# Start-up reordering of the projection loads and products, and a reworked final iteration that splits the last pair's expansion and context evacuation between two engines

A Trainium2 kernel in raw Bass, reviewed for correctness before it was run.

## The reference

~~~python
import numpy as np
import jax
import jax.numpy as jnp
def _softmax(x, axis=-1):
    return jax.nn.softmax(x, axis=axis)
def _gelu(x):
    return jax.nn.gelu(x, approximate=True)
def _silu(x):
    return jax.nn.silu(x)
def _sigmoid(x):
    return jax.nn.sigmoid(x)
def _layernorm(x, axis=-1, eps=1e-05):
    m = jnp.mean(x, axis=axis, keepdims=True)
    v = jnp.var(x, axis=axis, keepdims=True)
    return (x - m) / jnp.sqrt(v + eps)
def _scatter_add(tgt, idx, src, axis=0):
    return tgt.at[idx].add(src)
def _segment_sum(src, seg, n):
    return jax.ops.segment_sum(src, seg, n)
kernel_name = 'mk_rec_standalone_d1_rec_r8_dde62c'
def setup_inputs(seed: int=0):
    np.random.seed(seed)
    _w = jnp.asarray
    def _rec_inputs():
        import jax
        import jax.numpy as jnp
        _rk = jax.random.key(seed)
        r_target_item = -9.80646e-05 + 1.00041 * jax.random.normal(jax.random.fold_in(_rk, 1), (2048, 128), jnp.float32)
        r_history_sequence = -9.97791e-05 + 0.999858 * jax.random.normal(jax.random.fold_in(_rk, 2), (2048, 200, 128), jnp.float32)
        r_mask = jax.random.randint(jax.random.fold_in(_rk, 3), (2048, 200), 0, 2, jnp.int32)
        return (r_target_item, r_history_sequence, r_mask)
    r_target_item, r_history_sequence, r_mask = _rec_inputs()
    def _L0_rec_setup():
        import jax, jax.numpy as jnp
        import numpy as np
        B, S, D = (512, 200, 128)
        A, H = (128, 4)
        HD = A // H
        SCALE = HD ** 0.5
        NEG = -1000000000.0
        key = jax.random.key(seed)
        ks = jax.random.split(key, 7)
        return {'target_item': jax.random.normal(ks[0], (B, D), dtype=jnp.float32), 'history_sequence': jax.random.normal(ks[1], (B, S, D), dtype=jnp.float32), 'mask': jax.random.randint(ks[2], (B, S), 0, 2, dtype=jnp.int32), 'W_q': jax.random.normal(ks[3], (D, A), dtype=jnp.float32) / np.sqrt(D), 'W_k': jax.random.normal(ks[4], (D, A), dtype=jnp.float32) / np.sqrt(D), 'W_v': jax.random.normal(ks[5], (D, A), dtype=jnp.float32) / np.sqrt(D), 'W_o': jax.random.normal(ks[6], (A, D), dtype=jnp.float32) / np.sqrt(A)}
    _L0_rec_all = _L0_rec_setup()
    _L0_rec_in = {k: v for k, v in _L0_rec_all.items() if k in ('W_q', 'W_k', 'W_v', 'W_o')}
    del _L0_rec_all
    return {'r_target_item': r_target_item, 'r_history_sequence': r_history_sequence, 'r_mask': r_mask, 'L0_rec_W_q': _L0_rec_in['W_q'], 'L0_rec_W_k': _L0_rec_in['W_k'], 'L0_rec_W_v': _L0_rec_in['W_v'], 'L0_rec_W_o': _L0_rec_in['W_o']}
def reference(r_target_item, r_history_sequence, r_mask, L0_rec_W_q, L0_rec_W_k, L0_rec_W_v, L0_rec_W_o):
    import jax
    import jax.numpy as jnp
    def _L0_rec_ref(target_item, history_sequence, mask, W_q, W_k, W_v, W_o):
        import jax, jax.numpy as jnp
        import numpy as np
        B, S, D = (512, 200, 128)
        A, H = (128, 4)
        HD = A // H
        SCALE = HD ** 0.5
        NEG = -1000000000.0
        b = target_item.shape[0]
        q = (target_item @ W_q).reshape(b, H, HD)
        k = (history_sequence @ W_k).reshape(b, S, H, HD)
        v = (history_sequence @ W_v).reshape(b, S, H, HD)
        scores = jnp.einsum('bhd,bshd->bhs', q, k) / SCALE
        scores = jnp.where(mask[:, None, :] == 0, NEG, scores)
        attn = jax.nn.softmax(scores, axis=-1)
        out = jnp.einsum('bhs,bshd->bhd', attn, v).reshape(b, A)
        return out @ W_o
    y = _L0_rec_ref(r_target_item, r_history_sequence, r_mask, L0_rec_W_q, L0_rec_W_k, L0_rec_W_v, L0_rec_W_o)
    return y
_drawn_inputs = setup_inputs
def setup_inputs(seed=0):
    import zlib
    import numpy as np
    out = dict(_drawn_inputs(seed))
    spreads = {}
    factors = {}
    for name, (base, spread) in spreads.items():
        noise = np.random.default_rng([zlib.crc32(name.encode()), seed]).standard_normal(out[name].shape)
        drawn = base * np.exp(spread * noise) if base else spread * noise
        out[name] = jnp.asarray(drawn.astype(out[name].dtype))
    for name, factor in factors.items():
        out[name] = (out[name] * factor).astype(out[name].dtype)
    return out
~~~

## The kernel before

This version passed the check below.

~~~python
from contextlib import ExitStack
import concourse.bass as bass
from concourse import mybir
ALU = mybir.AluOpType
ACT = mybir.ActivationFunctionType
AX = mybir.AxisListType
F32 = mybir.dt.float32
I32 = mybir.dt.int32
def target_attention(nc, target_t, history, mask, w_q_t, w_k_t, w_v_t, w_o, out):
    B, S, D = history.shape
    P = 128
    H = 4
    HD = D // H
    Q = 32
    T = 25
    J = S // T
    A = 4
    B4 = 4
    GROUP = A * B4
    PAIR = 2 * GROUP
    NP = B // PAIR
    RING = 3
    SLOTS = 2 * RING
    ROUND = RING * PAIR
    NR = (NP + RING - 1) // RING
    BLOCKS = 3
    PIECES = ((0, 4), (4, 12), (12, T))
    SIGNAL = (0, 0, 1)
    TQ = 7
    BIG = 3e38
    INV_SCALE = float(HD) ** -0.5
    LOOPS = (NP - 1) // RING
    IDLE = (24, 36)
    WARM = 3
    CHUNKS = ((P, 640), (640, 1152), (1152, 1664), (1664, B))
    assert D == P and GROUP * J == P and S == T * J and NP == RING * LOOPS + 1
    history_v = history.rearrange("b (j t) d -> (b j) t d", t=T)
    with ExitStack() as ctx:
        def sb(name, shape, dt=F32):
            return ctx.enter_context(nc.sbuf_tensor(name, shape, dt))
        def ps(name, shape):
            return ctx.enter_context(nc.psum_tensor(name, shape, F32))
        def sem(name):
            return ctx.enter_context(nc.semaphore(name))
        hist = [sb(f"hist{n}", [P, T, D]) for n in range(SLOTS)]
        blocks = [sb(f"blocks{n}", [P, T, 4, Q]) for n in range(BLOCKS)]
        u_pad = [sb(f"u_pad{n}", [P, 2, B4, 4, Q]) for n in range(RING)]
        p_pad = sb("p_pad", [P, T, 2, Q])
        mask_sb = [sb(f"mask{n}", [P, S], I32) for n in range(RING)]
        neg_score = [sb(f"neg_score{n}", [P, S]) for n in range(2)]
        bias = [sb(f"bias{n}", [P, S]) for n in range(2)]
        neg_max = sb("neg_max", [P, 1])
        probs = [sb(f"probs{n}", [P, S]) for n in range(2)]
        probs_t = sb("probs_t", [P, TQ, Q])
        row_sum = [sb(f"row_sum{n}", [P, 1]) for n in range(2)]
        inv_sum = sb("inv_sum", [P, 1])
        weights = sb("weights", [P, TQ * Q])
        ctx_sb = sb("ctx_sb", [P, 2, D])
        ctx_t = sb("ctx_t", [P, H, ROUND])
        out_sb = sb("out_sb", [ROUND, D])
        last_sb = sb("last_sb", [Q, D])
        x_t = sb("x_t", [P, NR * ROUND])
        u_sb = sb("u_sb", [P, H, B])
        w_in = sb("w_in", [P, 4, P])
        w_qk = sb("w_qk", [P, H, P])
        w_vo = sb("w_vo", [P, H, P])
        ident = sb("ident", [P, P])
        own = sb("own", [P, 8])
        place_sel = sb("place_sel", [P, 4, 2, B4, J])
        par_sel = sb("par_sel", [P, 2, Q])
        ps_s = [ps(f"ps_s{n}", [P, 512]) for n in range(RING)]
        ps_c = [ps(f"ps_c{n}", [P, 512]) for n in range(2)]
        ps_p = ps("ps_p", [P, 512])
        ps_u = ps("ps_u", [P, 512])
        ps_y = ps("ps_y", [P, 512])
        qk_loaded = sem("qk_loaded")
        vo_loaded = sem("vo_loaded")
        x_loaded = sem("x_loaded")
        near_loaded = sem("near_loaded")
        far_loaded = sem("far_loaded")
        x_zero = sem("x_zero")
        hist_loaded = [[sem(f"hist_loaded{n}_{h}") for h in range(SIGNAL[-1] + 1)] for n in range(SLOTS)]
        mask_loaded = [sem(f"mask_loaded{n}") for n in range(RING)]
        out_stored = sem("out_stored")
        ident_zero = sem("ident_zero")
        ident_ready = sem("ident_ready")
        u_pad_zero = sem("u_pad_zero")
        weights_zero = sem("weights_zero")
        inv_ready = sem("inv_ready")
        weighted = sem("weighted")
        own_ready = sem("own_ready")
        sel_ready = sem("sel_ready")
        w_qk_done = sem("w_qk_done")
        w_qk_copied = sem("w_qk_copied")
        w_vo_done = sem("w_vo_done")
        w_vo_copied = sem("w_vo_copied")
        u_done = sem("u_done")
        u_copied = sem("u_copied")
        half_done = sem("half_done")
        half_copied = sem("half_copied")
        u_pad_ready = sem("u_pad_ready")
        turned = sem("turned")
        scores_done = sem("scores_done")
        bias_ready = sem("bias_ready")
        max_ready = sem("max_ready")
        exp_done = sem("exp_done")
        probs_turned = sem("probs_turned")
        placed = sem("placed")
        expanded = sem("expanded")
        ctx_done = sem("ctx_done")
        ctx_copied = sem("ctx_copied")
        ctx_t_done = sem("ctx_t_done")
        ctx_t_copied = sem("ctx_t_copied")
        y_done = sem("y_done")
        y_copied = sem("y_copied")
        block = ctx.enter_context(nc.Block())
        def wait(eng, semaphore, count):
            if not isinstance(count, int) or count > 0:
                eng.wait_ge(semaphore, count)
        def rows_of(rnd):
            return min(ROUND, B - rnd * ROUND)
        @block.sync
        def _(sp):
            sp.dma_start(w_in[:, 0, :], w_q_t).then_inc(qk_loaded, 16)
            def load_mask(p):
                wait(sp, bias_ready, p - RING + 1)
                rows = mask[p * Q:(p + 1) * Q, :]
                sp.dma_start(mask_sb[p % RING][:, :],
                             rows.unsqueeze(1).broadcast_to([Q, H, S])).then_inc(mask_loaded[p % RING], 16)
            for p in range(NP):
                for h, (t0, t1) in enumerate(PIECES):
                    for i in range(2):
                        g = 2 * p + i
                        wait(sp, ctx_done, len(PIECES) * (p - RING) + h + 1)
                        sp.dma_start(
                            hist[g % SLOTS][:, t0:t1, :], history_v[g * P:(g + 1) * P, t0:t1, :],
                        ).then_inc(hist_loaded[g % SLOTS][SIGNAL[h]], 16)
                    if p == 0 and h == len(PIECES) - 2:
                        sp.dma_start(x_t[:, P:1152], target_t[:, P:1152]).then_inc(near_loaded, 16)
                if p == 0:
                    load_mask(0)
                    sp.dma_start(x_t[:, 1152:B], target_t[:, 1152:B]).then_inc(far_loaded, 16)
                if p + 1 < NP:
                    load_mask(p + 1)
            sp.wait_ge(out_stored, 16 * NR)
        @block.gpsimd
        def _(pool):
            pool.memset(ident[:, :], 0.0).then_inc(ident_zero, 1)
            pool.wait_ge(ident_zero, 1)
            pool.affine_select(out=ident[:, :], in_=ident[:, :], compare_op=ALU.not_equal, fill=1.0,
                               base=0, pattern=[[-1, P]], channel_multiplier=1).then_inc(ident_ready, 1)
            for pad in u_pad:
                pool.memset(pad[:, :, :, :, :], 0.0).then_inc(u_pad_zero, 1)
            pool.memset(weights[:, :], 0.0).then_inc(weights_zero, 1)
            pool.memset(ctx_sb[:, :, :], 0.0).then_inc(ctx_copied, 2)
            pool.memset(ctx_t[:, :, :], 0.0).then_inc(ctx_t_copied, 1)
            pool.memset(x_t[:, B:NR * ROUND], 0.0).then_inc(x_zero, 1)
            pool.wait_ge(ident_ready, 1)
            for l in range(2):
                pool.tensor_copy(place_sel[:, :, l], ident[:, :].rearrange("p (b x j) -> p x b j", b=B4, x=4),
                                 ).then_inc(sel_ready, 1)
            shares = ident[:, :].rearrange("p (i e r) -> p e i r", i=2, e=2)
            pool.tensor_tensor(par_sel[:, :, :], shares[:, 0], shares[:, 1], ALU.add).then_inc(sel_ready, 1)
            pool.wait_ge(u_pad_zero, RING)
            def spread(p):
                pool.wait_ge(u_copied, p // RING + 1)
                if p >= 4:
                    pool.wait_ge(half_copied, 2 * (1 + (p - 4) // 16))
                wait(pool, scores_done, 2 * (p - RING) + 2)
                source = u_sb[:, :, p * PAIR:(p + 1) * PAIR].rearrange("p h (i a b) -> p a i b h", i=2, a=A)
                for k in range(4):
                    wait(pool, u_pad_ready, 16 * p + 4 * k)
                    for a in range(A):
                        c = (a + k) % 4
                        pad = u_pad[p % RING][Q * a:Q * a + Q, 0, 0, c, H * a:H * a + H]
                        to = bass.AP(pad.tensor, pad.offset,
                                     [list(pad.ap[0]), [16 * Q + 16, 2], [4 * Q, B4], [1, H]])
                        pool.tensor_copy(to, source[Q * c:Q * c + Q, a]).then_inc(u_pad_ready, 1)
            def mask_bias(p):
                pool.wait_ge(mask_loaded[p % RING], 16 * (p // RING + 1))
                pool.tensor_scalar(bias[p % 2][:, :], mask_sb[p % RING][:, :], 0.0, BIG,
                                   ALU.is_equal, ALU.mult).then_inc(bias_ready, 1)
            pool.wait_ge(sel_ready, 3)
            spread(0)
            pool.wait_ge(u_pad_ready, 16)
            mask_bias(0)
            pool.wait_ge(bias_ready, 1)
            spread(1)
            pool.wait_ge(u_pad_ready, 32)
            mask_bias(1)
            for p in range(NP):
                if p + 2 < NP:
                    pool.wait_ge(bias_ready, p + 2)
                    spread(p + 2)
                    pool.wait_ge(u_pad_ready, 16 * p + 48)
                    pool.wait_ge(max_ready, p + 1)
                    mask_bias(p + 2)
                if p % RING == 2 and p > RING:
                    r = p // RING - 1
                    pool.wait_ge(y_copied, r + 1)
                    pool.dma_start(out[r * ROUND:(r + 1) * ROUND, :], out_sb[:, :]).then_inc(out_stored, 16)
            pool.wait_ge(y_copied, NR - 1)
            pool.dma_start(out[(NR - 2) * ROUND:(NR - 1) * ROUND, :], out_sb[:, :]).then_inc(out_stored, 16)
            pool.wait_ge(y_copied, NR)
            pool.dma_start(out[(NR - 1) * ROUND:B, :], last_sb[:, :]).then_inc(out_stored, 16)
        @block.tensor
        def _(pe):
            def combine(r):
                pe.wait_ge(u_copied, r)
                for h in (2, 3):
                    mm = pe.matmul(ps_u[:, h * ROUND:(h + 1) * ROUND], w_qk[:, h, :], x_t[:, bass.ds(r * ROUND, ROUND)],
                                   start=True, stop=True)
                mm.then_inc(u_done, 1)
            def combine_half(k):
                n0, n1 = CHUNKS[k]
                for h in range(2):
                    n = 2 * k + h
                    if 2 <= n < 6:
                        pe.wait_ge(half_copied, n - 1)
                    pe.matmul(of_half[n][:, 0:n1 - n0], w_qk[:, h, :], x_t[:, n0:n1],
                              start=True, stop=True).then_inc(half_done, 1)
            def scores(p, ring, i, released=None):
                pe.wait_ge(turned, 5 * p + i + 4)
                if i == 0:
                    pe.wait_ge(u_pad_ready, 16 * p + 16)
                slot = (2 * ring + i) % BLOCKS
                for c in range(4):
                    for b in range(B4):
                        if released is not None and c == 3 and b == B4 - 1:
                            pe.wait_ge(expanded, released)
                        mm = pe.matmul(
                            ps_s[ring][Q * b:Q * b + Q, 0:S].rearrange("p (t j) -> p t j", j=J),
                            u_pad[ring][:, i, b, c, :],
                            blocks[slot][:, :, c, J * b:J * b + J],
                            start=(i == 0 and c == 0), stop=(i == 1 and c == 3),
                        )
                mm.then_inc(scores_done, 1)
            def place(q):
                pe.wait_ge(probs_turned, q + 1)
                for x in range(4):
                    for alpha in range(2):
                        mm = pe.matmul(
                            ps_p[64 * alpha:64 * alpha + 64, 0:4 * TQ * 16].rearrange(
                                "p (q x i r) -> p x q i r", q=TQ, x=4, i=2)[:, x],
                            place_sel[:, x].rearrange("p l b j -> p (l b j)"),
                            probs_t[:, :, :].rearrange("p q (i l r) -> p l q i r", i=2, l=2)[:, alpha],
                            start=True, stop=True,
                        )
                mm.then_inc(placed, 1)
            def context(ring, piece):
                t0, t1 = PIECES[piece]
                for t in range(t0, t1, 2):
                    for alpha in range(2):
                        rows = slice(64 * alpha, 64 * alpha + 64)
                        for i in range(2):
                            for par in range(min(2, t1 - t)):
                                at = Q * (2 * i + par)
                                mm = pe.matmul(
                                    ps_c[alpha][at:at + Q, 0:D],
                                    p_pad[rows, t + par, i, :],
                                    hist[2 * ring + i][rows, t + par, :],
                                    start=(t == 0), stop=(t + par + 2 >= T),
                                )
                mm.then_inc(ctx_done, 1)
            def turn_context():
                for alpha in range(2):
                    mm = pe.matmul(ps_y[:, 64 * alpha:64 * alpha + 64], ctx_sb[:, alpha, :],
                                   par_sel[:, :, :].rearrange("p i r -> p (i r)"), start=True, stop=True)
                mm.then_inc(ctx_t_done, 1)
            def outputs(q):
                pe.wait_ge(ctx_t_copied, q + 1)
                for h in range(H):
                    mm = pe.matmul(ps_u[0:ROUND, H * ROUND:H * ROUND + D], ctx_t[:, h, :], w_vo[:, h, :],
                                   start=(h == 0), stop=(h == H - 1))
                mm.then_inc(y_done, 1)
            def idle(count):
                for _ in range(count):
                    pe.matmul(ps_p[0:Q, 0:Q], ident[:, 0:Q], ident[:, 0:Q], start=True, stop=True)
            def step(q, ring, r):
                after = (ring + 1) % RING
                place(q)
                pe.wait_ge(ctx_copied, 2 * q + 2)
                turn_context()
                if ring == 0:
                    combine(r + 1)
                if ring == 1:
                    outputs(q - 1)
                scores(q + 1, after, 0)
                scores(q + 1, after, 1, q + 1)
                for piece in range(len(PIECES)):
                    context(ring, piece)
            of_head = (ps_s[0], ps_s[1], ps_s[2], ps_c[0])
            of_half = (ps_y, ps_p, ps_y, ps_p, ps_y, ps_p, ps_c[0], ps_c[1])
            pe.wait_ge(qk_loaded, 32)
            for h in range(H):
                rows = slice(h * HD, (h + 1) * HD)
                pe.matmul(of_head[h][:, 0:P], w_in[rows, 0, :], w_in[rows, 1, :],
                          start=True, stop=True).then_inc(w_qk_done, 1)
            pe.wait_ge(ident_ready, 1)
            idle(IDLE[0])
            pe.wait_ge(w_qk_copied, 4)
            pe.wait_ge(x_loaded, 16)
            for h in range(H):
                mm = pe.matmul(ps_u[:, h * P:(h + 1) * P], w_qk[:, h, :], x_t[:, 0:P], start=True, stop=True)
            mm.then_inc(u_done, 1)
            idle(IDLE[1])
            pe.wait_ge(near_loaded, 16)
            combine_half(0)
            pe.wait_ge(vo_loaded, 32)
            for h in range(H):
                rows = slice(h * HD, (h + 1) * HD)
                pe.matmul(of_head[h][:, P:2 * P], w_in[rows, 2, :], w_in[rows, 3, :],
                          start=True, stop=True).then_inc(w_vo_done, 1)
            pe.wait_ge(w_vo_copied, 4)
            pe.wait_ge(sel_ready, 3)
            pe.wait_ge(x_zero, 1)
            combine_half(1)
            pe.wait_ge(far_loaded, 16)
            combine_half(2)
            scores(0, 0, 0)
            scores(0, 0, 1)
            pe.wait_ge(half_copied, 6)
            combine_half(3)
            with pe.Fori(0, LOOPS) as r:
                step(3 * r, 0, r)
                step(3 * r + 1, 1, r)
                step(3 * r + 2, 2, r)
            place(NP - 1)
            pe.wait_ge(ctx_copied, 2 * NP)
            turn_context()
            pe.wait_ge(ctx_t_copied, NP - 1)
            for _ in range(4 * WARM):
                pe.transpose(ps_s[1][:, 0:P], ident[:, :], ident[:, :])
            pe.wait_ge(expanded, NP)
            for piece in range(len(PIECES)):
                context(0, piece)
            outputs(NP - 1)
            pe.wait_ge(ctx_copied, 2 * NP + 2)
            turn_context()
            pe.wait_ge(ctx_t_copied, NP + 1)
            for h in range(H):
                mm = pe.matmul(ps_p[0:Q, 0:D], ctx_t[:, h, 0:Q], w_vo[:, h, :], start=(h == 0), stop=(h == H - 1))
            mm.then_inc(y_done, 1)
        @block.scalar
        def _(act):
            act.dma_start(w_in[:, 1, :], w_k_t).then_inc(qk_loaded, 16)
            act.dma_start(x_t[:, 0:P], target_t[:, 0:P]).then_inc(x_loaded, 16)
            for n, w in ((2, w_v_t), (3, w_o)):
                act.dma_start(w_in[:, n, :], w).then_inc(vo_loaded, 16)
            def copy_combined(r):
                act.wait_ge(u_done, r + 1)
                n0, n1 = r * ROUND, min(B, (r + 1) * ROUND)
                act.copy(u_sb[:, 2:4, n0:n1],
                         ps_u[:, 0:H * ROUND].rearrange("p (h n) -> p h n", h=H)[:, 2:4, 0:n1 - n0]).then_inc(u_copied, 1)
            def copy_half(k):
                n0, n1 = CHUNKS[k]
                for h in range(2):
                    n = 2 * k + h
                    act.wait_ge(half_done, n + 1)
                    act.copy(u_sb[:, h, n0:n1], of_half[n][:, 0:n1 - n0]).then_inc(half_copied, 1)
            def exponent(p):
                act.wait_ge(max_ready, p + 1)
                act.activation(probs[p % 2][:, :], neg_score[p % 2][:, :], ACT.Exp, bias=neg_max[:, 0:1],
                               scale=-1.0, accum_out=row_sum[p % 2][:, 0:1]).then_inc(exp_done, 1)
            def normalise(p):
                act.wait_ge(inv_ready, p + 1)
                if p == 0:
                    act.wait_ge(weights_zero, 1)
                wait(act, probs_turned, p)
                act.activation(weights[:, 0:S], probs[p % 2][:, :], ACT.Copy,
                               scale=inv_sum[:, 0:1]).then_inc(weighted, 1)
            def expand(p):
                act.wait_ge(placed, p + 1)
                act.wait_ge(own_ready, 1)
                wait(act, ctx_done, len(PIECES) * p)
                source = ps_p[:, 0:T * 16].rearrange("p (n l h) -> p l n h", l=2, h=H)
                for k in range(8):
                    op = act.activation(
                        p_pad[:, :, :, H * k:H * k + H].rearrange("p t i h -> p (t i) h"),
                        source[:, k // 4], ACT.Copy, scale=own[:, k:k + 1])
                op.then_inc(expanded, 1)
            def finish(p):
                act.wait_ge(ctx_done, len(PIECES) * (p + 1))
                act.wait_ge(ctx_t_done, p + 1)
                for alpha in range(2):
                    act.copy(ctx_sb[:, alpha, :], ps_c[alpha][:, 0:D]).then_inc(ctx_copied, 1)
            def copy_context(p):
                act.wait_ge(ctx_t_done, p + 2)
                act.wait_ge(y_done, p // RING + 1)
                at = (p % RING) * PAIR
                act.copy(
                    ctx_t[:, :, at:at + PAIR].rearrange("p h (i l n) -> p i l n h", i=2, l=2),
                    ps_y[:, 0:P].rearrange("p (l i n h) -> p i l n h", l=2, i=2, h=H),
                ).then_inc(ctx_t_copied, 1)
            def store(r):
                act.wait_ge(y_done, r + 2)
                wait(act, out_stored, 16 * r)
                act.copy(out_sb[:, :], ps_u[0:ROUND, H * ROUND:H * ROUND + D]).then_inc(y_copied, 1)
            of_head = (ps_s[0], ps_s[1], ps_s[2], ps_c[0])
            of_half = (ps_y, ps_p, ps_y, ps_p, ps_y, ps_p, ps_c[0], ps_c[1])
            for h in range(H):
                act.wait_ge(w_qk_done, h + 1)
                act.mul(w_qk[:, h, :], of_head[h][:, 0:P], -INV_SCALE).then_inc(w_qk_copied, 1)
            act.wait_ge(u_done, 1)
            act.copy(u_sb[:, :, 0:P], ps_u[:, :].rearrange("p (h n) -> p h n", h=H)).then_inc(u_copied, 1)
            copy_half(0)
            for h in range(H):
                act.wait_ge(w_vo_done, h + 1)
                act.copy(w_vo[:, h, :], of_head[h][:, P:2 * P]).then_inc(w_vo_copied, 1)
            copy_half(1)
            copy_half(2)
            for q in range(NP):
                exponent(q)
                normalise(q)
                if q == 0:
                    copy_half(3)
                if q >= 1:
                    finish(q - 1)
                expand(q)
                if q >= 1:
                    copy_context(q - 1)
                r = q // RING
                if q % RING == 0 and r + 1 < NR:
                    copy_combined(r + 1)
                if q % RING == 1 and r >= 1:
                    store(r - 1)
            finish(NP - 1)
            copy_context(NP - 1)
            store(NR - 2)
            act.wait_ge(y_done, NR + 1)
            act.copy(last_sb[:, :], ps_p[0:Q, 0:D]).then_inc(y_copied, 1)
        @block.vector
        def _(dve):
            dve.wait_ge(ident_ready, 1)
            dve.tensor_reduce(own[:, :], ident[:, :].rearrange("p (l k j) -> p k l j", l=2, k=8),
                              AX.XY, ALU.add).then_inc(own_ready, 1)
            def turn(p, i, half, t0=None, t1=None):
                g = 2 * p + i
                if t0 is None:
                    t0, t1 = ((0, 12), (12, T))[half]
                dve.wait_ge(hist_loaded[g % SLOTS][half], 16 * SIGNAL.count(half) * (g // SLOTS + 1))
                wait(dve, scores_done, g - BLOCKS + 1)
                dve.transpose(
                    blocks[g % BLOCKS][:, t0:t1].rearrange("p t c k -> p (t c k)"),
                    hist[g % SLOTS][:, t0:t1, :].rearrange("p t d -> p (t d)"),
                ).then_inc(turned, 1)
            def maximum(p):
                dve.wait_ge(scores_done, 2 * p + 2)
                dve.wait_ge(bias_ready, p + 1)
                wait(dve, exp_done, p)
                dve.tensor_tensor_reduce(out=neg_score[p % 2][:, :], in0=ps_s[p % RING][:, 0:S],
                                         in1=bias[p % 2][:, :], scale=1.0, scalar=BIG, op0=ALU.add, op1=ALU.min,
                                         accum_out=neg_max[:, 0:1]).then_inc(max_ready, 1)
            def reciprocal(p):
                dve.wait_ge(exp_done, p + 1)
                wait(dve, weighted, p)
                dve.reciprocal(inv_sum[:, :], row_sum[p % 2][:, :]).then_inc(inv_ready, 1)
            def turn_probs(p):
                dve.wait_ge(weighted, p + 1)
                wait(dve, placed, p)
                dve.transpose(probs_t[:, :, :].rearrange("p q r -> p (q r)"), weights[:, :]).then_inc(probs_turned, 1)
            for p in range(NP + 1):
                if p < NP:
                    turn(p, 0, 0)
                if p >= 1:
                    maximum(p - 1)
                if p < NP:
                    turn(p, 1, 0, 0, 6)
                if p >= 1:
                    reciprocal(p - 1)
                if p < NP:
                    turn(p, 1, 0, 6, 12)
                if p >= 1:
                    turn_probs(p - 1)
                if p < NP:
                    turn(p, 0, 1)
                    turn(p, 1, 1)
_INS = ["r_target_item", "r_history_sequence", "r_mask",
        "L0_rec_W_q", "L0_rec_W_k", "L0_rec_W_v", "L0_rec_W_o"]
def kernel(**inputs):
    import numpy as np
    import concourse.bacc as bacc
    from concourse.bass_utils import run_bass_kernel_spmd
    nc = bacc.Bacc("TRN2", target_bir_lowering=False, num_devices=1)
    arrays, args = {}, []
    for name in _INS:
        a = np.asarray(inputs[name])
        if name == "r_mask":
            a = a.reshape(-1, 2, 4, 4, 8, 25).transpose(0, 3, 1, 2, 5, 4).reshape(-1, 200)
        if name in ("r_target_item", "L0_rec_W_q", "L0_rec_W_k", "L0_rec_W_v"):
            a = a.T
        a = np.ascontiguousarray(a)
        arrays[name] = a
        args.append(nc.dram_tensor(name, a.shape, mybir.dt.from_np(a.dtype), kind="ExternalInput").ap())
    out = nc.dram_tensor("out", arrays["r_target_item"].shape[::-1], F32, kind="ExternalOutput").ap()
    target_attention(nc, *args, out)
    return run_bass_kernel_spmd(nc, [arrays], core_ids=[0]).results[0]["out"]
~~~

## The change

The change shortens both ends of the attention pipeline. At the start, SP's part of the target load is cut into three pieces, and the second combined-projection chunk runs before the value/output weight product, so the tensor engine waits less. At the end, the last pair's probabilities are placed in two PSUM banks, so ScalarE and VectorE each expand half of them, and the two engines then evacuate one context bank each. The last pair's turned context goes into spare space in `w_in`, so it need not wait for the previous round's output product to finish reading `ctx_t`.

~~~diff
--- before.py
+++ after.py
@@ -30,9 +30,9 @@
     BIG = 3e38
     INV_SCALE = float(HD) ** -0.5
     LOOPS = (NP - 1) // RING
     IDLE = (24, 36)
-    WARM = 3
+    WARM = 2
     CHUNKS = ((P, 640), (640, 1152), (1152, 1664), (1664, B))
     assert D == P and GROUP * J == P and S == T * J and NP == RING * LOOPS + 1
     history_v = history.rearrange("b (j t) d -> (b j) t d", t=T)
     with ExitStack() as ctx:
@@ -67,17 +67,20 @@
         ident = sb("ident", [P, P])
         own = sb("own", [P, 8])
         place_sel = sb("place_sel", [P, 4, 2, B4, J])
         par_sel = sb("par_sel", [P, 2, Q])
+        last_t = w_in[:, :, 0:Q]
         ps_s = [ps(f"ps_s{n}", [P, 512]) for n in range(RING)]
         ps_c = [ps(f"ps_c{n}", [P, 512]) for n in range(2)]
         ps_p = ps("ps_p", [P, 512])
+        of_last = (ps_p, ps_s[2])
         ps_u = ps("ps_u", [P, 512])
         ps_y = ps("ps_y", [P, 512])
         qk_loaded = sem("qk_loaded")
         vo_loaded = sem("vo_loaded")
         x_loaded = sem("x_loaded")
         near_loaded = sem("near_loaded")
+        mid_loaded = sem("mid_loaded")
         far_loaded = sem("far_loaded")
         x_zero = sem("x_zero")
         hist_loaded = [[sem(f"hist_loaded{n}_{h}") for h in range(SIGNAL[-1] + 1)] for n in range(SLOTS)]
         mask_loaded = [sem(f"mask_loaded{n}") for n in range(RING)]
@@ -107,8 +110,9 @@
         probs_turned = sem("probs_turned")
         placed = sem("placed")
         expanded = sem("expanded")
         ctx_done = sem("ctx_done")
+        half_expanded = sem("half_expanded")
         ctx_copied = sem("ctx_copied")
         ctx_t_done = sem("ctx_t_done")
         ctx_t_copied = sem("ctx_t_copied")
         y_done = sem("y_done")
@@ -134,13 +138,15 @@
                         wait(sp, ctx_done, len(PIECES) * (p - RING) + h + 1)
                         sp.dma_start(
                             hist[g % SLOTS][:, t0:t1, :], history_v[g * P:(g + 1) * P, t0:t1, :],
                         ).then_inc(hist_loaded[g % SLOTS][SIGNAL[h]], 16)
-                    if p == 0 and h == len(PIECES) - 2:
+                    if p == 0 and h == 0:
                         sp.dma_start(x_t[:, P:1152], target_t[:, P:1152]).then_inc(near_loaded, 16)
+                    if p == 0 and h == 1:
+                        sp.dma_start(x_t[:, 1152:1664], target_t[:, 1152:1664]).then_inc(mid_loaded, 16)
                 if p == 0:
                     load_mask(0)
-                    sp.dma_start(x_t[:, 1152:B], target_t[:, 1152:B]).then_inc(far_loaded, 16)
+                    sp.dma_start(x_t[:, 1664:B], target_t[:, 1664:B]).then_inc(far_loaded, 16)
                 if p + 1 < NP:
                     load_mask(p + 1)
             sp.wait_ge(out_stored, 16 * NR)
         @block.gpsimd
@@ -305,42 +311,55 @@
             mm.then_inc(u_done, 1)
             idle(IDLE[1])
             pe.wait_ge(near_loaded, 16)
             combine_half(0)
+            combine_half(1)
             pe.wait_ge(vo_loaded, 32)
             for h in range(H):
                 rows = slice(h * HD, (h + 1) * HD)
                 pe.matmul(of_head[h][:, P:2 * P], w_in[rows, 2, :], w_in[rows, 3, :],
                           start=True, stop=True).then_inc(w_vo_done, 1)
+            pe.wait_ge(mid_loaded, 16)
+            combine_half(2)
             pe.wait_ge(w_vo_copied, 4)
             pe.wait_ge(sel_ready, 3)
             pe.wait_ge(x_zero, 1)
-            combine_half(1)
-            pe.wait_ge(far_loaded, 16)
-            combine_half(2)
             scores(0, 0, 0)
             scores(0, 0, 1)
             pe.wait_ge(half_copied, 6)
+            pe.wait_ge(far_loaded, 16)
             combine_half(3)
             with pe.Fori(0, LOOPS) as r:
                 step(3 * r, 0, r)
                 step(3 * r + 1, 1, r)
                 step(3 * r + 2, 2, r)
-            place(NP - 1)
+            pe.wait_ge(probs_turned, NP)
+            for l in range(2):
+                for x in range(4):
+                    for alpha in range(2):
+                        mm = pe.matmul(
+                            of_last[l][64 * alpha:64 * alpha + 64, 0:4 * TQ * 8].rearrange(
+                                "p (q x i h) -> p x q i h", q=TQ, x=4, i=2)[:, x],
+                            place_sel[:, x].rearrange("p l b j -> p (l b j)"),
+                            probs_t[:, :, :].rearrange("p q (i m l h) -> p m l q i h", i=2, m=2, l=2)[:, alpha, l],
+                            start=True, stop=True,
+                        )
+                mm.then_inc(placed, 1)
             pe.wait_ge(ctx_copied, 2 * NP)
             turn_context()
             pe.wait_ge(ctx_t_copied, NP - 1)
             for _ in range(4 * WARM):
                 pe.transpose(ps_s[1][:, 0:P], ident[:, :], ident[:, :])
             pe.wait_ge(expanded, NP)
+            pe.wait_ge(half_expanded, 1)
             for piece in range(len(PIECES)):
                 context(0, piece)
-            outputs(NP - 1)
             pe.wait_ge(ctx_copied, 2 * NP + 2)
             turn_context()
+            outputs(NP - 1)
             pe.wait_ge(ctx_t_copied, NP + 1)
             for h in range(H):
-                mm = pe.matmul(ps_p[0:Q, 0:D], ctx_t[:, h, 0:Q], w_vo[:, h, :], start=(h == 0), stop=(h == H - 1))
+                mm = pe.matmul(ps_p[0:Q, 0:D], last_t[:, h, :], w_vo[:, h, :], start=(h == 0), stop=(h == H - 1))
             mm.then_inc(y_done, 1)
         @block.scalar
         def _(act):
             act.dma_start(w_in[:, 1, :], w_k_t).then_inc(qk_loaded, 16)
@@ -372,13 +391,15 @@
             def expand(p):
                 act.wait_ge(placed, p + 1)
                 act.wait_ge(own_ready, 1)
                 wait(act, ctx_done, len(PIECES) * p)
+                last = p == NP - 1
                 source = ps_p[:, 0:T * 16].rearrange("p (n l h) -> p l n h", l=2, h=H)
-                for k in range(8):
+                of_even = ps_p[:, 0:T * 8].rearrange("p (n h) -> p n h", h=H)
+                for k in range(4 if last else 8):
                     op = act.activation(
                         p_pad[:, :, :, H * k:H * k + H].rearrange("p t i h -> p (t i) h"),
-                        source[:, k // 4], ACT.Copy, scale=own[:, k:k + 1])
+                        of_even if last else source[:, k // 4], ACT.Copy, scale=own[:, k:k + 1])
                 op.then_inc(expanded, 1)
             def finish(p):
                 act.wait_ge(ctx_done, len(PIECES) * (p + 1))
                 act.wait_ge(ctx_t_done, p + 1)
@@ -403,12 +424,12 @@
                 act.mul(w_qk[:, h, :], of_head[h][:, 0:P], -INV_SCALE).then_inc(w_qk_copied, 1)
             act.wait_ge(u_done, 1)
             act.copy(u_sb[:, :, 0:P], ps_u[:, :].rearrange("p (h n) -> p h n", h=H)).then_inc(u_copied, 1)
             copy_half(0)
+            copy_half(1)
             for h in range(H):
                 act.wait_ge(w_vo_done, h + 1)
                 act.copy(w_vo[:, h, :], of_head[h][:, P:2 * P]).then_inc(w_vo_copied, 1)
-            copy_half(1)
             copy_half(2)
             for q in range(NP):
                 exponent(q)
                 normalise(q)
@@ -423,10 +444,14 @@
                 if q % RING == 0 and r + 1 < NR:
                     copy_combined(r + 1)
                 if q % RING == 1 and r >= 1:
                     store(r - 1)
-            finish(NP - 1)
-            copy_context(NP - 1)
+            act.wait_ge(ctx_done, len(PIECES) * NP)
+            act.wait_ge(ctx_t_done, NP)
+            act.copy(ctx_sb[:, 0, :], ps_c[0][:, 0:D]).then_inc(ctx_copied, 1)
+            act.wait_ge(ctx_t_done, NP + 1)
+            act.copy(last_t.rearrange("p h (i l n) -> p i l n h", i=2, l=2),
+                     ps_y[:, 0:P].rearrange("p (l i n h) -> p i l n h", l=2, i=2, h=H)).then_inc(ctx_t_copied, 1)
             store(NR - 2)
             act.wait_ge(y_done, NR + 1)
             act.copy(last_sb[:, :], ps_p[0:Q, 0:D]).then_inc(y_copied, 1)
         @block.vector
@@ -474,8 +499,18 @@
                     turn_probs(p - 1)
                 if p < NP:
                     turn(p, 0, 1)
                     turn(p, 1, 1)
+            dve.wait_ge(placed, NP + 1)
+            dve.wait_ge(ctx_done, len(PIECES) * (NP - 1))
+            for k in range(4, 8):
+                op = dve.tensor_scalar(p_pad[:, :, :, H * k:H * k + H].rearrange("p t i h -> p (t i) h"),
+                                       of_last[1][:, 0:T * 8].rearrange("p (n h) -> p n h", h=H),
+                                       own[:, k:k + 1], None, ALU.mult)
+            op.then_inc(half_expanded, 1)
+            dve.wait_ge(ctx_done, len(PIECES) * NP)
+            dve.wait_ge(ctx_t_done, NP)
+            dve.tensor_copy(ctx_sb[:, 1, :], ps_c[1][:, 0:D]).then_inc(ctx_copied, 1)
 _INS = ["r_target_item", "r_history_sequence", "r_mask",
         "L0_rec_W_q", "L0_rec_W_k", "L0_rec_W_v", "L0_rec_W_o"]
 def kernel(**inputs):
     import numpy as np
~~~

## The check

The check is the build for the chip, then a run in the instruction-level simulator with its race detector on. The run must end, and the outputs must be finite and agree with the reference within bounds. The ways it can end:

A. it passes
B. a data race: two accesses to the same memory (SBUF, PSUM or DRAM) that nothing orders, a PSUM bank conflict among them
C. a semaphore race: a wait that different increments can meet, or an increment or clear that is not ordered with a wait and can change what the wait sees
D. deadlock or hang: instructions wait on each other for ever, whether the build finds the cycle, the simulator stops, or the run times out
E. NaN or inf turns up in an output or on the way
F. wrong values: finite, but they differ from the reference by more than the check allows
G. a read of memory that was never written or still holds another tile's data, or an access out of bounds
H. the build refuses the kernel: no space, an operand or instruction that the hardware rules do not allow, or a check of the builder such as low-precision accumulation
I. the chip stops the program with an error

## The review, before the run

Constants: NP = 64, LOOPS = 21, NR = 22, and `PIECES` has three entries. The last pair is p = 63, on ring 0.

**Start-up loads.** `near_loaded` covers x_t 128:1152, which is chunks 0 and 1. `mid_loaded` covers 1152:1664, chunk 2, and `far_loaded` covers 1664:2048, chunk 3. Each chunk's product follows its own wait. `combine(1..21)` runs only inside the loop, after all three waits. None of these DMAs sits behind a wait on SP.

**Start-up PSUM.** `of_half` alternates ps_y and ps_p for n = 0..5. Chunks n = 2..5 wait `half_copied` n-1, so each bank has been drained first. ACT's order (copy_half 0, 1, the w_vo copies, copy_half 2) matches PE's, so there is no cycle. `combine_half(2)` runs beside the w_vo copies but in other banks. `scores(0,0,0)` still follows `w_vo_copied` 4. `place(0)` and the first `turn_context` still follow `half_copied` 6.

**Split placement, indices.** The old rhs split was (i, l, r), with r later read as (l, h). The new split (i m l h), taken at `[:, alpha, l]`, selects the same elements. The output column is 8t + 4i + h with t = 4q + x. `of_even` and the VectorE view read 200 columns as 50 × 4, which is (t, i) by h. All 224 columns on all 128 rows are written. k = 0..3 uses l = 0 and k = 4..7 uses l = 1, as `k // 4` did.

**Split placement, banks.** ps_p was last read by `expand(62)`. That precedes `normalise(63)` on ACT, hence `weighted` 64 and `probs_turned` 64. ps_s[2] was last read by `maximum(62)`, which precedes `turn_probs(63)` on VectorE. ACT reads ps_p while PE fills ps_s[2], a different bank. The warm transposes use ps_s[1].

**`placed`.** It reaches 64 after l = 0 and 65 after l = 1. ACT waits 64 and VectorE waits `NP + 1` = 65. `turn_probs` never waits above 63.

**p_pad.** ACT writes columns 0..15 and VectorE writes 16..31 of each 32, so the bytes are disjoint. Both wait `ctx_done` 189, so context(62) has finished reading. PE waits `expanded` 64 and `half_expanded` 1. VectorE wrote `own` itself, but its `ctx_done` wait follows ACT's use of `own_ready` through `expanded`, so that read is ordered.

**ctx_sb and `ctx_copied`.** The count is 2 from Pool plus 126 from `finish(0..62)`, which gives 128. ACT and VectorE then add one each, for 130. The two last increments are mutually unordered, but the only later wait is 130 and needs both. Neither can reach the 128 wait early, because both follow `ctx_t_done` 64, which PE raises after that wait. The engines read ps_c[0] and ps_c[1], which are separate banks.

**The place that deserves the least trust: ps_y in the tail.** `outputs(NP - 1)`, with its `ctx_t_copied` 64 wait, used to stand before the last `turn_context`. It now stands after it. What protects ps_y from being overwritten while `copy_context(62)` reads it is `pe.wait_ge(ctx_copied, 2 * NP + 2)`. ACT's share of that count comes after `copy_context(62)` in ACT's own order. Every `step` already relies on this: `finish(q-1)` follows `copy_context(q-2)` on ACT. The hazard is closed.

**last_t.** `w_in` was last read by the w_vo products, and ACT waited for `w_vo_done` at start-up. PE reads it after `ctx_t_copied` 65 = 1 + 63 + 1. The rearrangement is that of `ctx_t`, with h stride 128 instead of 96.

**Outputs.** `y_done` is 21 from the loop, 22 from `outputs(63)` and 23 from the last product, matching `store(20)` and `NR + 1`. ps_u was drained by `store(19)`, which precedes `copy_context(62)` on ACT. The final write to ps_p follows `expanded` 64.

**Build and numerics.** The new operands have at most three free dimensions on the matmuls, and VectorE takes one PSUM input and a [P, 1] fp32 scalar. All values stay finite. Two more semaphores stay under the 256 on the core, of which some are reserved.

Chances: A 90%, B 4%, C 1%, D 1%, E 0.5%, F 1.5%, G 0.5%, H 1%, I 0.5%.

Forecast: A.

## The result

The version passed the check. It also gave the right result on a Trainium2 chip.

## An earlier try

An earlier version of this change failed with a data race:

~~~text
PsumBankConflict: PSUM bank conflict (core 0): DVE READ(ps_p) and the earlier Activation READ(ps_p) both use PSUM bank 5, partitions 0-31, and nothing orders them: the earlier instruction is Activation instruction #883 and engine DVE is only synchronized with Activation instructions through #880. Two engines may not access one 2048-byte PSUM bank within the same 32-partition quadrant at the same time, reads included and whether or not their bytes overlap (here partitions 0-127 on Activation and 0-127 on DVE): the bank is one single-ported RAM per partition and the hardware does not arbitrate. On trn2 the NEFF runs to completion and NRT reports TRAINIUM_NC_ERROR_TYPE_PSUM_COLLISION (NRT_EXEC_COMPLETED_WITH_ERR, code 1004), a colliding read can return corrupted data and a colliding Activation or DVE write is mostly dropped; measured for every pairing of a PE write, an Activation read or write and a DVE read or write in one block, clean across quadrants and across banks. Order the two with a semaphore wait, or put them on different banks. (neuron-cc's scheduler fences such pairs, in a pass concourse does not run; Tile serializes the accesses to each PSUM bank.)
[cut]
~~~

From that version to this one:

~~~diff
--- before.py
+++ after.py
@@ -72,6 +72,7 @@
         ps_s = [ps(f"ps_s{n}", [P, 512]) for n in range(RING)]
         ps_c = [ps(f"ps_c{n}", [P, 512]) for n in range(2)]
         ps_p = ps("ps_p", [P, 512])
+        of_last = (ps_p, ps_s[2])
         ps_u = ps("ps_u", [P, 512])
         ps_y = ps("ps_y", [P, 512])
         qk_loaded = sem("qk_loaded")
@@ -331,7 +332,18 @@
                 step(3 * r, 0, r)
                 step(3 * r + 1, 1, r)
                 step(3 * r + 2, 2, r)
-            place(NP - 1)
+            pe.wait_ge(probs_turned, NP)
+            for l in range(2):
+                for x in range(4):
+                    for alpha in range(2):
+                        mm = pe.matmul(
+                            of_last[l][64 * alpha:64 * alpha + 64, 0:4 * TQ * 8].rearrange(
+                                "p (q x i h) -> p x q i h", q=TQ, x=4, i=2)[:, x],
+                            place_sel[:, x].rearrange("p l b j -> p (l b j)"),
+                            probs_t[:, :, :].rearrange("p q (i m l h) -> p m l q i h", i=2, m=2, l=2)[:, alpha, l],
+                            start=True, stop=True,
+                        )
+                mm.then_inc(placed, 1)
             pe.wait_ge(ctx_copied, 2 * NP)
             turn_context()
             pe.wait_ge(ctx_t_copied, NP - 1)
@@ -380,11 +392,13 @@
                 act.wait_ge(placed, p + 1)
                 act.wait_ge(own_ready, 1)
                 wait(act, ctx_done, len(PIECES) * p)
+                last = p == NP - 1
                 source = ps_p[:, 0:T * 16].rearrange("p (n l h) -> p l n h", l=2, h=H)
-                for k in range(8 if p < NP - 1 else 4):
+                of_even = ps_p[:, 0:T * 8].rearrange("p (n h) -> p n h", h=H)
+                for k in range(4 if last else 8):
                     op = act.activation(
                         p_pad[:, :, :, H * k:H * k + H].rearrange("p t i h -> p (t i) h"),
-                        source[:, k // 4], ACT.Copy, scale=own[:, k:k + 1])
+                        of_even if last else source[:, k // 4], ACT.Copy, scale=own[:, k:k + 1])
                 op.then_inc(expanded, 1)
             def finish(p):
                 act.wait_ge(ctx_done, len(PIECES) * (p + 1))
@@ -486,12 +500,12 @@
                 if p < NP:
                     turn(p, 0, 1)
                     turn(p, 1, 1)
-            dve.wait_ge(placed, NP)
+            dve.wait_ge(placed, NP + 1)
             dve.wait_ge(ctx_done, len(PIECES) * (NP - 1))
-            source = ps_p[:, 0:T * 16].rearrange("p (n l h) -> p l n h", l=2, h=H)
             for k in range(4, 8):
                 op = dve.tensor_scalar(p_pad[:, :, :, H * k:H * k + H].rearrange("p t i h -> p (t i) h"),
-                                       source[:, k // 4], own[:, k:k + 1], None, ALU.mult)
+                                       of_last[1][:, 0:T * 8].rearrange("p (n h) -> p n h", h=H),
+                                       own[:, k:k + 1], None, ALU.mult)
             op.then_inc(half_expanded, 1)
             dve.wait_ge(ctx_done, len(PIECES) * NP)
             dve.wait_ge(ctx_t_done, NP)
~~~

## Which parts matter

Each of these was run through the same check:

- the change without its part at lines 138 to 314 (from `if p == 0 and h == len(PIECES) - 2:`) of the kernel before: deadlocked ("DeadlockException: Deadlock detected! / simulate(): machine quiescent with 15 timeline(s) still parked — deadlock: /   core 0 I-1023: parked on SemWait { wait: SyncWait { sync_type: semaphore, id: 143, ant_name: Some("max_ready"), wait_mode: sem_ge_imm, wait_value: Some(1), wait_reg: None }, receive_overhead_ns: 8 }")
- the change without its part at lines 317 to 328 (from `combine_half(1)`) of the kernel before: failed with a data race ("PsumBankConflict: PSUM bank conflict (core 0): PE WRITE(ps_y) and the earlier Activation READ(ps_y) both use PSUM bank 7, partitions 0-31, and nothing orders them: the earlier instruction is Activation instruction #18 and engine PE is only synchronized with Activation instructions through #17. Two engines may not access one 2048-byte PSUM bank within the same 32-partition quadrant at the same time, reads included and whether or not their bytes overlap (here partitions 0-127 on Activation and 0-127 on PE): the bank is one single-ported RAM per partition a")
- the change without its part at lines 410 to 478 (from `copy_half(1)`) of the kernel before: failed with a data race ("PsumBankConflict: PSUM bank conflict (core 0): Activation READ(ps_y) and the earlier PE WRITE(ps_y) both use PSUM bank 7, partitions 0-31, and nothing orders them: the earlier instruction is PE instruction #77 and engine Activation is only synchronized with PE instructions through #76. Two engines may not access one 2048-byte PSUM bank within the same 32-partition quadrant at the same time, reads included and whether or not their bytes overlap (here partitions 0-127 on PE and 0-127 on Activation): the bank is one single-ported RAM per partition and the h")

## Why

**Split expansion of the last pair.** This is the place the earlier try decides. There both engines expanded the last pair out of `ps_p`: ScalarE took k = 0..3 and VectorE took k = 4..7, after `dve.wait_ge(placed, NP)`. The tool reported "DVE READ(ps_p) and the earlier Activation READ(ps_p)", with VectorE "only synchronized with Activation instructions through #880".

Counting ScalarE's instructions from one, with its four DMAs included, `normalise(63)` is #880, the two copies of `finish(62)` are #881 and #882, and the first `activation` of `expand(63)` is #883. So #883 is the last pair's expansion itself. The two halves used different columns of one bank, which does not help.

The final version leaves those reads unordered but puts them in different banks: `of_last = (ps_p, ps_s[2])`. ScalarE reads `ps_p` after `placed` 64. VectorE reads `ps_s[2]` after `dve.wait_ge(placed, NP + 1)`, that is 65. A wait of 64 would let VectorE read while the second half is still being written (not run).

**The borrowed bank is free.** Pair 62 is on ring 2, so `ps_s[2]` was last read by `maximum(62)`. `pe.wait_ge(probs_turned, NP)` needs `turn_probs(63)`, which is later on VectorE. The same wait covers `ps_p`: `expand(62)` precedes `normalise(63)`, whose `weighted` count `turn_probs(63)` needs.

**`p_pad`.** ScalarE writes columns 0..15 of each 32 and VectorE writes 16..31. Both wait for `ctx_done` 189, so context(62) has finished reading it. PE needs both `expanded` 64 and `pe.wait_ge(half_expanded, 1)`. Without the second wait, PE could read VectorE's half early (not run).

**Tail counts.** `ctx_copied` is 2 + 126 = 128, then one from each engine gives 130, matching `2 * NP + 2`. `ctx_t_copied` is 1 + 63 + 1 = 65. `y_done` is 21, then 22, then 23. The last turn may overwrite `ps_y` because ScalarE's share of 130 comes after `copy_context(62)` in its own order.

**Start-up.** `ps_y` and `ps_p` alternate, and `pe.wait_ge(half_copied, n - 1)` lets a product in only after the bank's previous copy. This holds only if each chunk is produced once and copied once, in the same order. The three runs with a part left out break that.

- Without lines 317 to 328, PE runs `combine_half(1)` twice. The repeat's wait for `half_copied` 1 was met long before, so it writes `ps_y` while ScalarE copies n = 4 from it. By the same count that copy is #18, and #17 is the last `w_vo` copy, which PE had waited for.
- Without lines 410 to 478, ScalarE runs `copy_half(1)` twice. The repeat reads `ps_y` for n = 2 on an old `half_done` while PE writes n = 4. Counting matmuls from one, that product is #77 and the last `w_vo` product is #76.
- Without lines 138 to 314, PE never issues chunks 1 and 2 at all. In code order ScalarE stands at `copy_half(1)`, ahead of the `w_vo` copies. PE has issued chunk 0 and the `w_vo` products and stands at `pe.wait_ge(w_vo_copied, 4)`. ScalarE waits for `half_done` 3 from PE, and PE waits for copies that ScalarE has not reached. The printed wait on `max_ready` 1 is downstream: no scores are ever produced.

**What is not settled.** All three reduced versions fail in start-up, so they say nothing about the tail. No run that reaches the tail removes `half_expanded`, moves `last_t` back to `ctx_t`, or, with the two-bank placement in place, changes `placed, NP + 1`. Those arguments rest on the code and on the passing run. No timing is shown.

## On a chip

The chip run gave the right result, so nothing about correctness on that run is left open, but no status code or time is shown. The Trainium skill, "PSUM — Partial Sum Buffer", says two engines reading one bank and quadrant at once raise an error and mostly get wrong data. The separation by bank matters there too, and it does not depend on how the two engines' timing falls.

## The review in hindsight

The forecast of A was right. The deciding steps were the bank paragraph, which shows that `ps_p` and `ps_s[2]` are both free behind `probs_turned` 64, and the split of `placed` into 64 and 65. The start-up paragraph also checked what the reduced runs later broke: it matched ScalarE's order of copies with PE's order of products and named the `half_copied` n-1 wait.

One real gap remains. For the split expansion, the review paired ScalarE's reads with PE's writes ("ACT reads ps_p while PE fills ps_s[2], a different bank"). It never stated the pair that the earlier try failed on: ScalarE and VectorE reading at the same time with no wait between them. It made that check for `ps_c[0]` and `ps_c[1]`, but left it implicit for `of_last`.

It gave its least trust to `ps_y` in the tail. That place was worked out correctly, but the earlier failure points to the expansion banks as the tighter spot.

## What to carry to other kernels

When one engine's reads of a PSUM tile are split between ScalarE and VectorE, check the two readers against each other. Disjoint columns of one bank still conflict where the partition quadrants are shared, so give each reader its own bank or order them with a wait.
When a bank is borrowed for this, find its last reader and writer and the waits that cover them.
When a step is moved in a pipeline that counts with cumulative semaphores, check that it is issued once and consumed once, in the same order on both engines. In the reduced runs a repeat passed on old counts and missing products deadlocked.
